# A change to a kernel

A Trainium2 kernel in raw Bass. Each change is traced through the code before it is run; then its result is given, and at the end why.

## The inputs

From the reference program:

~~~python
kernel_name = 'mk_seq_preln_d1_jaxref_r8_5f08cf'
~~~

The reference program's inputs, by name, type and shape:

~~~text
L0_attn_x: float32 [4, 1024, 128]
L0_attn_W_in: float32 [8, 16, 64]
L0_attn_conv_w: float32 [8, 32, 4]
L0_attn_conv_b: float32 [8, 32]
L0_attn_W_xp: float32 [8, 32, 33]
L0_attn_W_dt: float32 [8, 1, 32]
L0_attn_b_dt: float32 [8, 32]
L0_attn_A_log: float32 [8, 32, 16]
L0_attn_Dp: float32 [8, 32]
L0_attn_W_out: float32 [8, 32, 16]
L0_ffn_Wr: float32 [128, 8]
L0_ffn_br: float32 [8]
L0_ffn_W1: float32 [8, 128, 256]
L0_ffn_b1: float32 [8, 256]
L0_ffn_W2: float32 [8, 256, 128]
L0_ffn_b2: float32 [8, 128]
~~~

## The kernel

This version passes the check below. Parts that the changes do not touch are left out, as marked.

~~~python
from contextlib import ExitStack
import concourse.bass as bass
from concourse import mybir
F32 = mybir.dt.float32
BF16 = mybir.dt.bfloat16
ALU = mybir.AluOpType
ACT = mybir.ActivationFunctionType
AX_X = mybir.AxisListType.X
P = 128
H = 8
DH = P // H
NT, NS, NQ = 2, 4, 4
DI = NT * NS * NQ
DT = NS * NQ
N = 16
E = 8
HID = 256
TOK = 512
SEQ = 1024
TT = TOK // P
TAPS = 4
# ... lines 22 to 30 stand in the diff
K_ORD = K_HM2 + H
K_END = K_ORD + TT * E
C_CW, C_CB = 0, NT * TAPS
C_XP = C_CB + NT
C_BDT = C_XP + NT * XP
# ... lines 36 to 41 stand in the diff
    n_chunks = x.shape[0] // TOK
    n_pairs = n_chunks // 2
    ctx = ExitStack()
    with ctx:
        def sb(name, shape, dt=F32):
            return ctx.enter_context(nc.sbuf_tensor(name, shape, dt))
        def sem(name):
            return ctx.enter_context(nc.semaphore(name))
# ... lines 50 to 58 left out
        w1 = sb("w1", [P, E, HID])
        b1 = sb("b1", [P, E * 2])
        w2 = sb("w2", [P, E, 2, P])
        b2 = sb("b2", [E, P])
# ... lines 63 to 68 left out
        minus_half = sb("minus_half", [P, TT])
# ... lines 70 to 78 left out
        xc = sb("xc", [P, 2, NT, TOK])
# ... lines 80 to 82 left out
        val = sb("val", [P, 2, NT, TOK])
        pieces = sb("pieces", [P, 3, 2, NT, TOK], BF16)
# ... lines 85 to 90 left out
        yg = sb("yg", [P, NT, TOK])
        xres = sb("xres", [P, TT, P])
        x2 = sb("x2", [P, TT, P])
        st6c = sb("st6c", [P, TT, 6])
        mvc = sb("mvc", [P, TT, 2])
        varc = sb("varc", [P, TT])
        rstdc = sb("rstdc", [P, TT])
        xn2 = sb("xn2", [P, TT, P])
        xn2T = sb("xn2T", [P, TOK])
        lg = sb("lg", [P, TT, E])
# ... lines 101 to 105 left out
        both = sb("both", [P, TT, E])
        shifted = sb("shifted", [P, TT, E])
        expo = sb("expo", [P, TT, E])
        masked = sb("masked", [P, TT, E])
        total = sb("total", [P, TT])
        inv = sb("inv", [P, TT])
        gates = sb("gates", [P, TT, E])
        gT = sb("gT", [E, TOK])
        hid = sb("hid", [P, 2, 2, TOK])
        acc = sb("acc", [P, TT, P])
        ps_dt = [ctx.enter_context(nc.psum_tensor(f"ps_dt{i}", [P, TOK], F32)) for i in range(2)]
        ps_dx = [ctx.enter_context(nc.psum_tensor(f"ps_dx{i}", [P, TOK], F32)) for i in range(2)]
        ps_y = ctx.enter_context(nc.psum_tensor("ps_y", [P, TOK], F32))
        ps_a = ctx.enter_context(nc.psum_tensor("ps_a", [P, TOK], F32))
        ps_c = [ctx.enter_context(nc.psum_tensor(f"ps_c{i}", [P, TOK], F32)) for i in range(2)]
        ident = cst[:, K_ID:K_ID + P]
# ... lines 122 to 124 left out
        order = cst[:, K_ORD:K_ORD + TT * E].rearrange("p (t e) -> p t e", t=TT)
# ... lines 126 to 143 left out
        s_bc = sem("bc_ready")
        s_spa = sem("softplus_act")
        s_dt = sem("dt_ready")
        s_dx = sem("dtx_ready")
        s_pc = sem("pieces_act")
        s_re = sem("pieces_pool")
        s_sk = sem("stack_loaded")
# ... lines 151 to 163 left out
        s_st2 = sem("c_stats")
        s_rs2 = sem("c_rstd")
        s_xn2 = sem("c_normalized")
        s_t2 = sem("xn2_transposed")
        s_x2T = sem("xn2T_ready")
        s_lo = sem("router_full")
        s_rt = sem("routing_steps")
        s_ex = sem("router_exp")
# ... lines 172 to 178 stand in the diff
        s_ad = sem("expert_added")
        s_ao = sem("acc_parts")
        s_out = sem("out_stored")
        R_STEPS = 18
# ... lines 183 to 188 stand in the diff
            step(1, 0, None, 1)
            with eng.Fori(0, n_pairs - 1) as k:
                step(2 * k + 2, 2 * k + 1, 2 * k, 0)
                step(2 * k + 3, 2 * k + 2, 2 * k + 1, 1)
            step(None, n_chunks - 1, n_chunks - 2, 0)
            step(None, None, n_chunks - 1, 1)
        def nonneg(eng, s, value):
            if isinstance(value, int) and value <= 0:
                return
            eng.wait_ge(s, value)
        @block.sync
        def _(sp):
            sp.dma_start(cst[:, :], consts).then_inc(s_w1, 16)
            sp.dma_start(chn[:, :], chan).then_inc(s_w1, 16)
            sp.dma_start(win_c[:, :], w_in).then_inc(s_w1, 16)
            sp.dma_start(wdt_b[:, :], w_dt.partition_broadcast(P)).then_inc(s_w1, 16)
            sp.dma_start(alog[:, :], a_log).then_inc(s_w1, 16)
            sp.dma_start(w1[:, :, :], w_1.rearrange("e d h -> d e h")).then_inc(s_w2, 16)
            sp.dma_start(w2[:, :, :, :], w_2.rearrange("e (k h) d -> h e k d", h=P)).then_inc(s_w2, 16)
            sp.dma_start(wr[:, :], w_r).then_inc(s_w2, 16)
            sp.dma_start(br[:, :], b_r).then_inc(s_w2, 16)
            sp.dma_start(b1[:, :], b_1).then_inc(s_w2, 16)
            sp.dma_start(b2[:, :], b_2).then_inc(s_w2, 16)
            def load(dst, c, done):
                rows = x[bass.ds(c * TOK, TOK), :].rearrange("(t p) c -> p t c", p=P)
                sp.dma_start(dst[:, :, :], rows).then_inc(done, 16)
            def step(ca, cb, cc, par):
                if ca is not None:
# ... lines 217 to 225 stand in the diff
                if cc is not None:
                    sp.wait_ge(s_ad, 1 + E * (cc + 1))
                    rows = out[bass.ds(cc * TOK, TOK), :].rearrange("(t p) c -> p t c", p=P)
                    sp.dma_start(rows, acc[:, :, :]).then_inc(s_out, 16)
                    sp.wait_ge(s_out, 16 * (cc + 1))
                    if not (isinstance(cc, int) and cc == n_chunks - 1):
                        load(xres, cc + 1, s_xr)
                elif cb is not None:
# ... lines 234 to 236 left out
        def _(pool):
            def product(c, i, par):
                n = DI * c + i
                pool.wait_ge(s_h, n + 1)
                if i % NS == 0:
                    nonneg(pool, s_y, NR * c + i // NS - 1)
                if i == 0:
                    pool.wait_ge(s_bc, 2 * c + 2)
                pool.tensor_tensor(prod[:, n_mod(i), :], state[:, n_mod(i), :], bc[:, par, 1, :],
                                   ALU.mult).then_inc(s_pr, 1)
# ... lines 247 to 253 stand in the diff
                            g = i // NS
# ... lines 255 to 290 stand in the diff
                pool.tensor_tensor(yg[:, T, :], yg[:, T, :], sz[:, par, T, :], ALU.mult).then_inc(s_yg, 1)
            pool.wait_ge(s_sel, 1)
            steps(pool, step)
        @block.scalar
        def _(act):
            act.wait_ge(s_w1, 16 * SMALL)
            act.preload_act_table_set("natural_log_exp_and_others")
            act.activation(pos_a[:, :], alog[:, :], ACT.Exp).then_inc(s_apos, 1)
            def decays(c, i):
                n = DI * c + i
                T, q, s = channel(i)
                d = DT * T + NQ * s + q
                act.wait_ge(s_bdt, n + 1)
                nonneg(act, s_h, n - RING + 1)
                act.activation(decay[:, n_mod(i), :], ps_dt[i % 2][:, :], ACT.Exp,
                               scale=neg_a[:, d:d + 1]).then_inc(s_de, 1)
            def a_copy(dst, job, c, done):
                act.wait_ge(s_ta, 9 * c + job + 1)
                act.activation(dst, ps_a[:, :], ACT.Copy).then_inc(done, 1)
# ... lines 310 to 316 stand in the diff
                nonneg(act, s_dt, 2 * c + T)
                act.activation(soft[:, :], val[:, 0, T, :], ACT.Abs).then_inc(s_spa, 1)
                act.wait_ge(s_spa, 8 * c + 4 * T + 2)
                act.activation(soft[:, :], soft[:, :], ACT.Exp, scale=-1.0).then_inc(s_spa, 1)
                act.wait_ge(s_spa, 8 * c + 4 * T + 3)
                act.activation(soft[:, :], soft[:, :], ACT.Ln, bias=1.0).then_inc(s_spa, 1)
            def relu(c, e, half):
# ... lines 324 to 330 stand in the diff
                    nonneg(act, s_xn, TT * ca)
# ... lines 332 to 352 stand in the diff
                                    nonneg(act, s_yg, 2 * (ca - 1))
                                act.activation(sz[:, par, T, :], ps_a[:, :], ACT.Silu).then_inc(s_sz, 1)
# ... lines 355 to 398 stand in the diff
        def _(pe):
            pe.wait_ge(s_w1, 16 * SMALL)
            pe.wait_ge(s_sel, 1)
            pe.wait_ge(s_wmix, 1)
            def bcast(c, i, w, par):
                n = DI * c + i
                T, q, s = channel(i)
                if w == 0:
                    nonneg(pe, s_de, n - 1)
                    bank, done = ps_dt[i % 2], s_bdt
                else:
                    nonneg(pe, s_dr, n - 1)
                    bank, done = ps_dx[i % 2], s_bdx
                pe.matmul(bank[:, :], sel[:, q, :], stack[:, par, s, w, T, :],
                          start=True, stop=True).then_inc(done, 1)
            def y_group(c, g):
                q = g % NQ
                pe.wait_ge(s_pr, DI * c + NS * g + NS)
                if q == 0:
                    nonneg(pe, s_ys, 2 * c + g // NQ)
                for s in range(NS):
                    mm = pe.matmul(ps_y[32 * s:32 * s + 32, :], ysel[:, q, :], prod[:, n_mod(NS * g + s), :],
                                   start=(q == 0), stop=(q == NQ - 1))
                mm.then_inc(s_y, 1)
            def project(weights, rhs):
                for j, (a, b) in enumerate(zip(weights, rhs)):
# ... lines 425 to 552 stand in the diff
            wout2 = wout[:, :, :, :].rearrange("p t h i -> p t (h i)")
            steps(pe, step)
        @block.vector
        def _(dve):
            dve.wait_ge(s_w1, 16 * SMALL)
            dve.memset(ones[:, :], 1.0)
            dve.memset(minus_half[:, :], -0.5)
# ... lines 560 to 563 left out
            for T in range(NT):
# ... lines 565 to 568 left out
                for T2 in range(NT):
                    dve.scalar_tensor_tensor(
# ... lines 571 to 573 left out
                        op0=ALU.mult, op1=ALU.mult)
                last = dve.tensor_tensor(
                    wout[:, T, :, :],
                    chn[:, C_WO + T * DH:C_WO + (T + 1) * DH].unsqueeze(1).to_broadcast([P, H, DH]),
                    head_of_ch.unsqueeze(2).to_broadcast([P, H, DH]), ALU.mult)
            last.then_inc(s_wmix, 1)
            dve.wait_ge(s_apos, 1)
# ... lines 581 to 586 stand in the diff
                nonneg(dve, s_h, n - 3)
                dve.tensor_tensor(drive[:, i % 4, :], ps_dx[i % 2][:, :], bc[:, par, 0, :],
                                  ALU.mult).then_inc(s_dr, 1)
            def scan(c, i, par):
                n = DI * c + i
                dve.wait_ge(s_de, n + 1)
                dve.wait_ge(s_dr, n + 1)
                if i % NS == 0 and (i >= RING) == (par == 0):
# ... lines 595 to 602 left out
                dve.tensor_tensor_scan(state[:, n_mod(i), :], decay[:, n_mod(i), :], drive[:, i % 4, :],
                                       initial, ALU.mult, ALU.add).then_inc(s_h, 1)
            def carries(c, i):
                return half(c, NR) + i // NS + 1
            def half(c, per):
# ... lines 608 to 610 left out
            def stats(src, st, m, v, done, c, k):
# ... lines 612 to 617 left out
                if k == 2:
                    dve.wait_ge(done, 9 * c + 2 * TT)
                    dve.tensor_scalar(v[:, :], m[:, :, 1], EPS, None, ALU.add).then_inc(done, 1)
            def normalize(src, m, r, dst, done):
                for t in range(TT):
                    dve.tensor_scalar(dst[:, t, :], src[:, t, :], m[:, t, 0:1], r[:, t:t + 1],
                                      ALU.subtract, ALU.mult).then_inc(done, 1)
            def conv(c, k):
                for T in range(NT):
                    taps = chn[:, C_CW + TAPS * T + k:C_CW + TAPS * T + k + 1]
                    src = xin[:, T, k:k + TOK]
                    if k == 0:
                        dve.wait_ge(s_xin, 2 * c + T + 1)
                        if T == 0:
                            nonneg(dve, s_xc, 2 * c)
                        dve.tensor_scalar(cv[:, T, :], src, taps, chn[:, C_CB + T:C_CB + T + 1],
                                          ALU.mult, ALU.add).then_inc(s_cv, 1)
                    else:
                        dve.wait_ge(s_cv, 8 * c + 2 * k + T - 1)
                        dve.scalar_tensor_tensor(out=cv[:, T, :], in0=src, scalar=taps, in1=cv[:, T, :],
                                                 op0=ALU.mult, op1=ALU.add).then_inc(s_cv, 1)
            def softplus(c, T):
                dve.wait_ge(s_spa, 8 * c + 4 * T + 4)
                dve.scalar_tensor_tensor(out=val[:, 0, T, :], in0=val[:, 0, T, :], scalar=0.0, in1=soft[:, :],
                                         op0=ALU.max, op1=ALU.add).then_inc(s_dt, 1)
            def skip(c, T, par):
# ... lines 644 to 646 left out
                dve.scalar_tensor_tensor(out=yg[:, T, :], in0=xc[:, par, T, :],
                                         scalar=chn[:, C_DP + T:C_DP + T + 1], in1=ps_y[:, :],
                                         op0=ALU.mult, op1=ALU.add).then_inc(s_ys, 1)
            def over_e(ap):
                return ap.unsqueeze(2).to_broadcast([P, TT, E])
            def routing(c, k):
                base = R_STEPS * c
                if k > 0:
                    dve.wait_ge(s_rt, base + k)
                if k == 0:
                    dve.wait_ge(s_lo, c + 1)
                    op = dve.tensor_copy(lg[:, :, :], ps_c[0][:, 0:TT * E].rearrange("p (t e) -> p t e", t=TT))
                elif k == 1:
                    op = dve.tensor_reduce(top[:, 0, :], lg[:, :, :], AX_X, ALU.max)
                elif k == 2:
                    op = dve.tensor_tensor(eq[:, 0, :, :], lg[:, :, :], over_e(top[:, 0, :]), ALU.is_equal)
                elif k == 3:
                    op = dve.tensor_tensor(eq[:, 0, :, :], eq[:, 0, :, :], order, ALU.mult)
                elif k == 4:
                    op = dve.tensor_reduce(first[:, 0, :], eq[:, 0, :, :], AX_X, ALU.max)
                elif k == 5:
                    op = dve.tensor_tensor(pick[:, 0, :, :], eq[:, 0, :, :], over_e(first[:, 0, :]), ALU.is_equal)
                elif k == 6:
                    op = dve.scalar_tensor_tensor(out=lg2[:, :, :], in0=pick[:, 0, :, :], scalar=-BIG,
                                                  in1=lg[:, :, :], op0=ALU.mult, op1=ALU.add)
                elif k == 7:
                    op = dve.tensor_reduce(top[:, 1, :], lg2[:, :, :], AX_X, ALU.max)
                elif k == 8:
                    op = dve.tensor_tensor(eq[:, 1, :, :], lg2[:, :, :], over_e(top[:, 1, :]), ALU.is_equal)
                elif k == 9:
                    op = dve.tensor_tensor(eq[:, 1, :, :], eq[:, 1, :, :], order, ALU.mult)
                elif k == 10:
                    op = dve.tensor_reduce(first[:, 1, :], eq[:, 1, :, :], AX_X, ALU.max)
                elif k == 11:
                    op = dve.tensor_tensor(shifted[:, :, :], lg[:, :, :], over_e(top[:, 0, :]), ALU.subtract)
                elif k == 12:
                    op = dve.tensor_tensor(pick[:, 1, :, :], eq[:, 1, :, :], over_e(first[:, 1, :]), ALU.is_equal)
                elif k == 13:
                    op = dve.tensor_tensor(both[:, :, :], pick[:, 0, :, :], pick[:, 1, :, :], ALU.add)
                elif k == 14:
                    dve.wait_ge(s_ex, c + 1)
                    op = dve.tensor_tensor(masked[:, :, :], expo[:, :, :], both[:, :, :], ALU.mult)
                elif k == 15:
                    op = dve.tensor_reduce(total[:, :], masked[:, :, :], AX_X, ALU.add)
                elif k == 16:
                    op = dve.reciprocal(inv[:, :], total[:, :])
                elif k == 17:
                    op = dve.tensor_tensor(gates[:, :, :], masked[:, :, :], over_e(inv[:, :]), ALU.mult)
# ... lines 695 to 775 stand in the diff
                                drives(cb, i + 1, bpar)
                            if k == 1:
# ... lines 778 to 783 stand in the diff
                            fill_a(ca, i, k, par)
# ... lines 785 to 795 stand in the diff
    import numpy as np
    import concourse.bacc as bacc
    from concourse.bass_utils import run_bass_kernel_spmd
# ... lines 799 to 837 left out
~~~

## The check

Each version is built for the chip and then run in the instruction-level simulator with its race detector on. The run must end, and the outputs must be finite and agree with the reference within bounds. A version can fail by a data race, a semaphore race, a deadlock, NaN or inf, wrong values, a read of memory that it has not written, or a refusal by the build. The simulator fills memory that was never written with NaN and refuses most reads of bytes that still belong to an earlier tile.

## Change 1, to the kernel above

~~~diff
--- before.py
+++ after.py
@@ -22,9 +22,15 @@
 EPS = 1e-5
 XP = 1 + 2 * N
 RING = 8
-SHIFT = 2
 LOOK = 3
 BIG = 3.0e38
+A_STAT, A_NORM, A_TURN, A_IN, A_CONV, A_SILU = 2, 4, 5, 6, 8, 12
+A_BC, A_DT, A_SPLIT = 13, 15, 17
+C_SKIP, C_OUT, C_NORM, C_TURN, C_ROUTE, C_GATES, C_BIAS = 2, 4, 6, 7, 9, 20, 22
+Y_AT = 6
+EXPERTS_AT = 10
+UNIT, LEVEL, Y_TIME = 0.85, 1.75, 0.9
+TAKEN = {A_SILU: 2.0, A_BC: 1.7, A_BC + 1: 1.7, A_DT: 1.7, A_DT + 2: 1.7}
 K_ID, K_SEL, K_YSEL = 0, 128, 128 + NQ * P
 K_HM1 = K_YSEL + NQ * 32
 K_HM2 = K_HM1 + H
@@ -36,6 +42,20 @@
 C_DP = C_BDT + NT
 C_WO = C_DP + NT
 C_END = C_WO + NT * DH
+def expert_slots():
+    order = [("hidden", 0, 0), ("hidden", 0, 1)]
+    for e in range(E):
+        order += [("hidden", e + 1, 0)] * (e + 1 < E) + [("out", e, 0)]
+        order += [("hidden", e + 1, 1)] * (e + 1 < E) + [("out", e, 1)]
+    slots = {i: [] for i in range(DI)}
+    room, n = 0.0, 0
+    for i in range(EXPERTS_AT, DI):
+        room += LEVEL - TAKEN.get(i, 0.0) - (Y_TIME if i % NS == Y_AT % NS else 0.0)
+        while n < len(order) and (room >= UNIT or i == DI - 1):
+            slots[i].append(order[n])
+            room -= UNIT
+            n += 1
+    return slots
 def channel(i):
     return i // DT, i % DT // NS, i % NS
 def build(nc, x, consts, chan, w_in, w_dt, a_log, w_r, b_r, w_1, b_1, w_2, b_2, out):
@@ -172,7 +192,7 @@
         s_gt = sem("gates_transposed")
         s_gT = sem("gT_ready")
         s_b2 = sem("b2_full")
-        s_ai = sem("acc_started")
+        s_ai = sem("b2_added")
         s_l1 = sem("hidden_full")
         s_re1 = sem("relu_ready")
         s_l2 = sem("expert_full")
@@ -183,6 +203,7 @@
         SMALL = 5
         FFN = 6
         NR = DI // NS
+        units = expert_slots()
         block = ctx.enter_context(nc.Block())
         def steps(eng, step):
             step(0, None, None, 0)
@@ -217,9 +238,9 @@
                     nonneg(sp, s_bdx, DI * (ca - 1))
                     for piece in range(3):
                         if piece < 2:
-                            sp.wait_ge(s_pc, 4 * ca + 2 * piece + 2)
+                            sp.wait_ge(s_pc, 8 * ca + 6 + 2 * piece)
                         else:
-                            sp.wait_ge(s_re, 4 * ca + 4)
+                            sp.wait_ge(s_re, 8 * ca + 8)
                         for s in range(NS):
                             sp.dma_start(stack[32 * piece:32 * piece + 32, par, s, :, :, :],
                                          pieces[32 * s:32 * s + 32, piece, :, :, :]).then_inc(s_sk, 16)
@@ -247,7 +268,6 @@
             def step(ca, cb, cc, par):
                 bpar = 1 - par
                 for i in range(DI):
-                    j = i - SHIFT
                     if cb is not None:
                         product(cb, i, bpar)
                         if bpar == 0 and i % NS == NS - 1:
@@ -255,36 +275,37 @@
                             r = n_mod(i - NS + 1)
                             pool.tensor_copy(carry[:, NS * g:NS * g + NS],
                                              state[:, r:r + NS, TOK - 1]).then_inc(s_ca, 1)
-                        if i == 20:
+                        if i == 28:
                             gate(cb, 0, bpar)
+                    if cc is not None:
+                        if i == C_SKIP:
+                            gate(cc, 1, par)
+                        if i == C_NORM:
+                            pool.wait_ge(s_st2, 9 * cc + 9)
+                            pool.tensor_tensor(rstdc[:, :], varc[:, :], minus_half[:, :], ALU.pow).then_inc(s_rs2, 1)
                     if ca is not None:
-                        if j == 1:
+                        if i == A_STAT + 1:
                             pool.wait_ge(s_st, 9 * ca + 9)
                             pool.tensor_tensor(rstd[:, :], var[:, :], minus_half[:, :], ALU.pow).then_inc(s_rs, 1)
-                        if j == 17:
-                            pool.wait_ge(s_dt, 2 * ca + 2)
-                            nonneg(pool, s_re, 4 * ca)
-                            pool.tensor_tensor(val[:, 1, :, :], val[:, 0, :, :], xc[:, par, :, :],
-                                               ALU.mult).then_inc(s_dx, 1)
-                        if j in (18, 19):
-                            w = j - 18
-                            if w == 0:
-                                pool.wait_ge(s_dx, ca + 1)
-                            pool.wait_ge(s_pc, 4 * ca + w + 1)
-                            pool.tensor_tensor(val[:, w, :, :], val[:, w, :, :], pieces[:, 0, w, :, :],
-                                               ALU.subtract).then_inc(s_re, 1)
-                        if j in (21, 22):
-                            w = j - 21
-                            pool.wait_ge(s_re, 4 * ca + w + 1)
-                            pool.wait_ge(s_pc, 4 * ca + 2 + w + 1)
-                            pool.tensor_tensor(pieces[:, 2, w, :, :], val[:, w, :, :], pieces[:, 1, w, :, :],
-                                               ALU.subtract).then_inc(s_re, 1)
-                    if cc is not None:
-                        if i == 2:
-                            gate(cc, 1, par)
-                        if i == 6:
-                            pool.wait_ge(s_st2, 9 * cc + 9)
-                            pool.tensor_tensor(rstdc[:, :], varc[:, :], minus_half[:, :], ALU.pow).then_inc(s_rs2, 1)
+                        for T in range(NT):
+                            k = i - A_SPLIT - 5 * T
+                            if k == 0:
+                                pool.wait_ge(s_dt, 2 * ca + T + 1)
+                                pool.tensor_tensor(val[:, 1, T, :], val[:, 0, T, :], xc[:, par, T, :],
+                                                   ALU.mult).then_inc(s_dx, 1)
+                            if k in (1, 2):
+                                w = k - 1
+                                if w == 0:
+                                    pool.wait_ge(s_dx, 2 * ca + T + 1)
+                                pool.wait_ge(s_pc, 8 * ca + 4 * T + w + 1)
+                                pool.tensor_tensor(val[:, w, T, :], val[:, w, T, :], pieces[:, 0, w, T, :],
+                                                   ALU.subtract).then_inc(s_re, 1)
+                            if k in (3, 4):
+                                w = k - 3
+                                pool.wait_ge(s_re, 8 * ca + 4 * T + w + 1)
+                                pool.wait_ge(s_pc, 8 * ca + 4 * T + 2 + w + 1)
+                                pool.tensor_tensor(pieces[:, 2, w, T, :], val[:, w, T, :], pieces[:, 1, w, T, :],
+                                                   ALU.subtract).then_inc(s_re, 1)
             def gate(c, T, par):
                 pool.wait_ge(s_ys, 2 * c + T + 1)
                 pool.wait_ge(s_sz, 2 * c + 2)
@@ -310,7 +331,7 @@
             def softplus(c, T):
                 act.wait_ge(s_ta, 9 * c + 7 + T + 1)
                 if T == 0:
-                    nonneg(act, s_re, 4 * c)
+                    nonneg(act, s_re, 8 * c)
                 act.activation(val[:, 0, T, :], ps_a[:, :], ACT.Identity,
                                bias=chn[:, C_BDT + T:C_BDT + T + 1]).then_inc(s_spa, 1)
                 act.wait_ge(s_spa, 8 * c + 4 * T + 1)
@@ -324,7 +345,7 @@
                 act.wait_ge(s_l1, 2 * E * c + 2 * e + half + 1)
                 if e >= 2:
                     act.wait_ge(s_l2, E * c + e - 1)
-                act.activation(hid[:, e % 2, half, :], ps_c[l1_bank(e, half)][:, :], ACT.Relu,
+                act.activation(hid[:, e % 2, half, :], ps_c[0][:, :], ACT.Relu,
                                bias=b1[:, 2 * e + half:2 * e + half + 1]).then_inc(s_re1, 1)
             def step(ca, cb, cc, par):
                 if ca is not None:
@@ -332,21 +353,32 @@
                     rows = x[bass.ds(ca * TOK, TOK), :].rearrange("(t p) c -> p t c", p=P)
                     act.dma_start(xt[:, :, :], rows).then_inc(s_x, 16)
                 for i in range(DI):
-                    j = i - SHIFT
-                    if cb is not None:
-                        if i == 0:
-                            decays(cb, 0)
-                        if i + 1 < DI:
-                            decays(cb, i + 1)
+                    if cb is not None and i + 1 < DI:
+                        decays(cb, i + 1)
+                    if ca is not None and i == DI - 1:
+                        decays(ca, 0)
+                    if cc is not None:
+                        if i == C_TURN:
+                            act.wait_ge(s_t2, cc + 1)
+                            act.activation(xn2T[:, :], ps_c[0][:, :], ACT.Copy).then_inc(s_x2T, 1)
+                        if i == C_ROUTE + 4:
+                            act.wait_ge(s_rt, R_STEPS * cc + 12)
+                            act.activation(expo[:, :, :], shifted[:, :, :], ACT.Exp).then_inc(s_ex, 1)
+                        if i == C_GATES:
+                            act.wait_ge(s_gt, cc + 1)
+                            act.activation(gT[:, :], ps_a[0:E, :], ACT.Copy).then_inc(s_gT, 1)
+                        for kind, e, half in units[i]:
+                            if kind == "hidden":
+                                relu(cc, e, half)
                     if ca is not None:
-                        if j == 3:
+                        if i == A_TURN:
                             a_copy(xnT[:, :], 0, ca, s_xnT)
-                        if j == 4:
+                        if i == A_IN:
                             act.wait_ge(s_pad, ca + 1)
                             a_copy(xin[:, 0, TAPS - 1:], 1, ca, s_xin)
-                        if j == 5:
+                        if i == A_IN + 1:
                             a_copy(xin[:, 1, TAPS - 1:], 2, ca, s_xin)
-                        if j == 8:
+                        if i == A_SILU:
                             for T in range(NT):
                                 act.wait_ge(s_ta, 9 * ca + 3 + T + 1)
                                 if T == 0:
@@ -355,44 +387,28 @@
                                 act.wait_ge(s_cv, 8 * ca + 7 + T)
                                 act.activation(xc[:, par, T, :], cv[:, T, :], ACT.Silu).then_inc(s_xc, 1)
                             act.preload_act_table_set("natural_log_exp_and_others")
-                        if j == 10:
+                        if i == A_BC:
                             nonneg(act, s_pr, DI * (ca - 1))
                             a_copy(bc[:, par, 0, :], 5, ca, s_bc)
-                        if j == 11:
+                        if i == A_BC + 1:
                             a_copy(bc[:, par, 1, :], 6, ca, s_bc)
-                        if j == 13:
-                            softplus(ca, 0)
-                        if j == 15:
-                            softplus(ca, 1)
-                        if j in (16, 18):
-                            w = (j - 16) // 2
-                            nonneg(act, s_sk, 16 * 12 * ca)
-                            if w == 0:
-                                act.wait_ge(s_dt, 2 * ca + 2)
-                            else:
-                                act.wait_ge(s_dx, ca + 1)
-                            act.activation(pieces[:, 0, w, :, :], val[:, w, :, :], ACT.Copy).then_inc(s_pc, 1)
-                        if j in (19, 20):
-                            w = j - 19
-                            act.wait_ge(s_re, 4 * ca + w + 1)
-                            act.activation(pieces[:, 1, w, :, :], val[:, w, :, :], ACT.Copy).then_inc(s_pc, 1)
-                    if cc is not None:
-                        if i == 8:
-                            act.wait_ge(s_t2, cc + 1)
-                            act.activation(xn2T[:, :], ps_c[1][:, :], ACT.Copy).then_inc(s_x2T, 1)
-                        if i == 9:
-                            relu(cc, 0, 0)
-                        if i == 10:
-                            relu(cc, 0, 1)
-                        if i == 13:
-                            act.wait_ge(s_rt, R_STEPS * cc + 12)
-                            act.activation(expo[:, :, :], shifted[:, :, :], ACT.Exp).then_inc(s_ex, 1)
-                        if i == 15:
-                            act.wait_ge(s_gt, cc + 1)
-                            act.activation(gT[:, :], ps_c[1][0:E, :], ACT.Copy).then_inc(s_gT, 1)
-                        if 17 <= i < 31:
-                            e = 1 + (i - 17) // 2
-                            relu(cc, e, (i - 17) % 2)
+                        if i in (A_DT, A_DT + 2):
+                            softplus(ca, (i - A_DT) // 2)
+                        for T in range(NT):
+                            k = i - A_SPLIT - 5 * T
+                            if k in (0, 1):
+                                w = k
+                                if (w, T) == (0, 0):
+                                    nonneg(act, s_sk, 16 * 12 * ca)
+                                if w == 0:
+                                    act.wait_ge(s_dt, 2 * ca + T + 1)
+                                else:
+                                    act.wait_ge(s_dx, 2 * ca + T + 1)
+                                act.activation(pieces[:, 0, w, T, :], val[:, w, T, :], ACT.Copy).then_inc(s_pc, 1)
+                            if k in (2, 3):
+                                w = k - 2
+                                act.wait_ge(s_re, 8 * ca + 4 * T + w + 1)
+                                act.activation(pieces[:, 1, w, T, :], val[:, w, T, :], ACT.Copy).then_inc(s_pc, 1)
             act.wait_ge(s_aneg, 1)
             steps(act, step)
         @block.tensor
@@ -425,128 +441,121 @@
                     mm = pe.matmul(ps_a[:, :], a, b, start=(j == 0), stop=(j == len(weights) - 1))
                 mm.then_inc(s_ta, 1)
             def stage_a(c, i, par):
-                j = i - SHIFT
                 xcs = [xc[:, par, T, :] for T in range(NT)]
-                if j == 3:
+                if i == A_TURN:
                     nonneg(pe, s_spa, 8 * c)
+                    nonneg(pe, s_ai, c - 1)
                     pe.wait_ge(s_xn, TT * (c + 1))
                     for t in range(TT):
                         mm = pe.transpose(ps_a[:, t * P:(t + 1) * P], xn[:, t, :], ident)
                     mm.then_inc(s_ta, 1)
-                if j == 4:
+                if i == A_IN:
                     pe.wait_ge(s_xnT, c + 1)
                     project([win2[:, 0, :]], [xnT[:, :]])
-                if j == 5:
+                if i == A_IN + 1:
                     pe.wait_ge(s_xin, 2 * c + 1)
                     project([win2[:, 1, :]], [xnT[:, :]])
-                if j == 6:
+                if i == A_IN + 2:
                     pe.wait_ge(s_xin, 2 * c + 2)
                     project([win2[:, 2, :]], [xnT[:, :]])
-                if j == 8:
+                if i == A_SILU:
                     pe.wait_ge(s_sz, 2 * c + 1)
                     project([win2[:, 3, :]], [xnT[:, :]])
-                if j == 10:
+                if i == A_BC:
                     pe.wait_ge(s_sz, 2 * c + 2)
                     pe.wait_ge(s_xc, 2 * c + 2)
                     project([wbc2[:, 0, T, :] for T in range(NT)], xcs)
-                if j == 11:
+                if i == A_BC + 1:
                     pe.wait_ge(s_bc, 2 * c + 1)
                     project([wbc2[:, 1, T, :] for T in range(NT)], xcs)
-                if j == 12:
+                if i == A_DT:
                     pe.wait_ge(s_bc, 2 * c + 2)
                     project([wdt2[:, T, 0, :] for T in range(NT)], xcs)
-                if j == 14:
+                if i == A_DT + 2:
                     pe.wait_ge(s_spa, 8 * c + 1)
                     project([wdt2[:, T, 1, :] for T in range(NT)], xcs)
             def hidden(c, e, half):
-                bank = ps_c[l1_bank(e, half)]
-                pe.matmul(bank[:, :], w1[:, e, half * P:(half + 1) * P], xn2T[:, :],
+                if (e, half) != (0, 0):
+                    pe.wait_ge(s_re1, 2 * E * c + 2 * e + half)
+                pe.matmul(ps_c[0][:, :], w1[:, e, half * P:(half + 1) * P], xn2T[:, :],
                           start=True, stop=True).then_inc(s_l1, 1)
-            def expert_out(c, e):
-                pe.wait_ge(s_re1, 2 * E * c + 2 * e + 2)
-                bank = ps_c[l2_bank(e)]
-                for t in range(TT):
+            def expert_out(c, e, part):
+                if part == 0:
+                    pe.wait_ge(s_re1, 2 * E * c + 2 * e + 2)
+                    if e == 0:
+                        pe.wait_ge(s_rt, R_STEPS * c + 1)
+                    else:
+                        pe.wait_ge(s_ad, 1 + E * c + e)
+                for t in range(2 * part, 2 * part + 2):
                     for half in range(2):
-                        mm = pe.matmul(bank[:, t * P:(t + 1) * P], hid[:, e % 2, half, t * P:(t + 1) * P],
+                        mm = pe.matmul(ps_c[1][:, t * P:(t + 1) * P], hid[:, e % 2, half, t * P:(t + 1) * P],
                                        w2[:, e, half, :], start=(half == 0), stop=(half == 1))
-                mm.then_inc(s_l2, 1)
+                if part == 1:
+                    mm.then_inc(s_l2, 1)
             def stage_c(c, i):
-                if i == 1:
+                if i == C_SKIP - 1:
                     y_group(c, NR - 1)
-                if i == 4:
+                if i == C_OUT:
                     pe.wait_ge(s_yg, 2 * c + 2)
                     pe.wait_ge(s_ad, 1 + E * c)
                     for t in range(TT):
                         for T in range(NT):
-                            mm = pe.matmul(ps_c[0][:, t * P:(t + 1) * P], yg[:, T, t * P:(t + 1) * P],
+                            mm = pe.matmul(ps_c[1][:, t * P:(t + 1) * P], yg[:, T, t * P:(t + 1) * P],
                                            wout2[:, T, :], start=(T == 0), stop=(T == NT - 1))
                     mm.then_inc(s_op, 1)
-                if i == 7:
+                if i == C_TURN:
                     pe.wait_ge(s_xn2, TT * (c + 1))
                     for t in range(TT):
-                        mm = pe.transpose(ps_c[1][:, t * P:(t + 1) * P], xn2[:, t, :], ident)
+                        mm = pe.transpose(ps_c[0][:, t * P:(t + 1) * P], xn2[:, t, :], ident)
                     mm.then_inc(s_t2, 1)
-                if i == 8:
+                if i == C_ROUTE:
                     pe.wait_ge(s_x2T, c + 1)
                     pe.wait_ge(s_x2, c + 1)
                     if isinstance(c, int):
                         pe.wait_ge(s_w2, 16 * FFN)
                     for t in range(TT):
-                        cols = ps_c[0][:, t * E:(t + 1) * E]
+                        cols = ps_c[1][:, t * E:(t + 1) * E]
                         pe.matmul(cols, xn2T[:, t * P:(t + 1) * P], wr[:, :], start=True, stop=False)
                         mm = pe.matmul(cols, ones[:, :], br[:, :], start=False, stop=True)
                     mm.then_inc(s_lo, 1)
-                    hidden(c, 0, 0)
-                if i == 9:
-                    pe.wait_ge(s_rt, R_STEPS * c + 1)
-                    hidden(c, 0, 1)
-                if i == 14:
+                if i == C_GATES:
                     pe.wait_ge(s_rt, R_STEPS * (c + 1))
-                    pe.wait_ge(s_re1, 2 * E * c + 1)
+                    pe.wait_ge(s_spa, a_done(c, 8, 5))
                     for t in range(TT):
-                        mm = pe.matmul(ps_c[1][0:E, t * P:(t + 1) * P], gates[:, t, :], ident, start=True, stop=True)
+                        mm = pe.matmul(ps_a[0:E, t * P:(t + 1) * P], gates[:, t, :], ident, start=True, stop=True)
                     mm.then_inc(s_gt, 1)
-                if i == 15:
+                if i == C_BIAS:
                     pe.wait_ge(s_gT, c + 1)
-                    pe.wait_ge(s_re1, 2 * E * c + 2)
                     for t in range(TT):
-                        mm = pe.matmul(ps_c[0][:, t * P:(t + 1) * P], gT[:, t * P:(t + 1) * P], b2[:, :],
+                        mm = pe.matmul(ps_a[:, t * P:(t + 1) * P], gT[:, t * P:(t + 1) * P], b2[:, :],
                                        start=True, stop=True)
                     mm.then_inc(s_b2, 1)
-                if 16 <= i < 30:
-                    e = (i - 16) // 2
-                    if i % 2 == 0:
-                        if e >= 1:
-                            pe.wait_ge(s_ad, 1 + E * c + e)
-                        hidden(c, e + 1, 0)
-                        if e == 0:
-                            pe.wait_ge(s_ai, c + 1)
-                        expert_out(c, e)
-                    else:
-                        pe.wait_ge(s_re1, 2 * E * c + 2 * (e + 1) + 1)
-                        hidden(c, e + 1, 1)
-                if i == 31:
-                    pe.wait_ge(s_ad, 1 + E * c + E - 1)
-                    expert_out(c, E - 1)
+                for kind, e, half in units[i]:
+                    (hidden if kind == "hidden" else expert_out)(c, e, half)
+            def a_done(c, per, at):
+                if isinstance(c, int) and c + 2 >= n_chunks:
+                    return per * n_chunks
+                return per * (c + 2) + at
             def step(ca, cb, cc, par):
                 bpar = 1 - par
-                if cb is not None:
-                    pe.wait_ge(s_sk, 16 * 12 * (cb + 1))
-                    for i in range(LOOK):
-                        bcast(cb, i, 0, bpar)
-                    bcast(cb, 0, 1, bpar)
                 for i in range(DI):
                     if cb is not None:
                         if i + LOOK < DI:
                             bcast(cb, i + LOOK, 0, bpar)
                         if i + 1 < DI:
                             bcast(cb, i + 1, 1, bpar)
-                        if i >= 6 and (i - 6) % NS == 0:
-                            y_group(cb, (i - 6) // NS)
+                        if i >= Y_AT and (i - Y_AT) % NS == 0:
+                            y_group(cb, (i - Y_AT) // NS)
+                    if ca is not None and i + LOOK >= DI:
+                        if i + LOOK == DI:
+                            pe.wait_ge(s_sk, 16 * 12 * (ca + 1))
+                        bcast(ca, i + LOOK - DI, 0, par)
+                        if i == DI - 1:
+                            bcast(ca, 0, 1, par)
+                    if cc is not None:
+                        stage_c(cc, i)
                     if ca is not None:
                         stage_a(ca, i, par)
-                    if cc is not None:
-                        stage_c(cc, i)
             win2 = win[:, :, :].rearrange("p (m e) h -> p m (e h)", m=4)
             wbc2 = wbc[:, :, :, :, :].rearrange("p b t h n -> p b t (h n)")
             wdt2 = wdt[:, :, :, :, :].rearrange("p k t d h -> p k t (d h)")
@@ -581,6 +590,7 @@
             dve.tensor_scalar(neg_a[:, :], pos_a[:, :], -1.0, None, ALU.mult).then_inc(s_aneg, 1)
             dve.wait_ge(s_aneg, 1)
             dve.memset(both[:, :, :], 0.0).then_inc(s_ad, 1)
+            dve.memset(inv[:, :], 0.0).then_inc(s_ai, 1)
             def drives(c, i, par):
                 n = DI * c + i
                 dve.wait_ge(s_bdx, n + 1)
@@ -695,81 +705,85 @@
                 op.then_inc(s_rt, 1)
             def add_expert(c, e):
                 dve.wait_ge(s_l2, E * c + e + 1)
-                if e > 0:
+                if e == 0:
+                    dve.wait_ge(s_rt, R_STEPS * (c + 1))
+                    before = x2
+                else:
                     dve.wait_ge(s_ad, 1 + E * c + e)
-                else:
-                    dve.wait_ge(s_ai, c + 1)
-                bank = ps_c[l2_bank(e)]
+                    before = acc
+                if e == last_out(C_BIAS - 1) + 1:
+                    dve.wait_ge(s_ai, c + 2)
                 for t in range(TT):
-                    op = dve.scalar_tensor_tensor(out=acc[:, t, :], in0=bank[:, t * P:(t + 1) * P],
-                                                  scalar=gates[:, t, e:e + 1], in1=acc[:, t, :],
+                    op = dve.scalar_tensor_tensor(out=acc[:, t, :], in0=ps_c[1][:, t * P:(t + 1) * P],
+                                                  scalar=gates[:, t, e:e + 1], in1=before[:, t, :],
                                                   op0=ALU.mult, op1=ALU.add)
                 op.then_inc(s_ad, 1)
+            def add_bias(c, e):
+                dve.wait_ge(s_b2, c + 1)
+                dve.wait_ge(s_ad, 1 + E * c + e + 1)
+                dve.tensor_tensor(acc[:, :, :], ps_a[:, :].rearrange("p (t d) -> p t d", t=TT),
+                                  acc[:, :, :], ALU.add).then_inc(s_ai, 1)
+            def last_out(i):
+                return max(e for j in range(i + 1) for kind, e, half in units[j] if (kind, half) == ("out", 1))
             def fill_a(c, i, k, par):
-                j = i - SHIFT
-                if j == 0 and k == 0:
+                if i == A_STAT and k == 0:
                     dve.wait_ge(s_x, 16 * (c + 1))
                     stats(xt, st6, mv, var, s_st, c, 0)
-                if j == 0 and k == 1:
+                if i == A_STAT and k == 1:
                     stats(xt, st6, mv, var, s_st, c, 1)
-                if j == 1 and k == 0:
+                if i == A_STAT + 1 and k == 0:
                     stats(xt, st6, mv, var, s_st, c, 2)
-                if j == 2 and k == 1:
+                if i == A_NORM and k == 1:
                     dve.wait_ge(s_rs, c + 1)
                     nonneg(dve, s_ta, 9 * (c - 1) + 1)
                     normalize(xt, mv, rstd, xn, s_xn)
-                if j == 3 and k == 0:
+                if i == A_TURN and k == 0:
                     nonneg(dve, s_cv, 8 * c)
                     if par == 0:
                         dve.memset(xin[:, :, 0:TAPS - 1], 0.0).then_inc(s_pad, 1)
                     else:
                         dve.tensor_copy(xin[:, :, 0:TAPS - 1], xin[:, :, TOK:TOK + TAPS - 1]).then_inc(s_pad, 1)
-                if j in (6, 7):
-                    if j == 6 and k == 0:
+                if A_CONV <= i < A_CONV + TAPS and k == 1:
+                    if i == A_CONV:
                         dve.wait_ge(s_pad, c + 1)
-                    conv(c, 2 * (j - 6) + k)
-                if j in (14, 16) and k == 1:
-                    softplus(c, (j - 14) // 2)
+                    conv(c, i - A_CONV)
+                if i in (A_DT + 1, A_DT + 3) and k == 1:
+                    softplus(c, (i - A_DT - 1) // 2)
             def fill_c(c, i, k, par):
-                if i == 2 and k == 0:
+                if i == C_SKIP and k == 0:
                     skip(c, 1, par)
-                if i == 5:
+                if i == C_OUT + 1:
                     if k == 0:
                         dve.wait_ge(s_op, c + 1)
                         dve.wait_ge(s_xr, 16 * (c + 1))
-                        dve.tensor_tensor(x2[:, :, :], ps_c[0][:, :].rearrange("p (t d) -> p t d", t=TT),
+                        dve.tensor_tensor(x2[:, :, :], ps_c[1][:, :].rearrange("p (t d) -> p t d", t=TT),
                                           xres[:, :, :], ALU.add).then_inc(s_x2, 1)
                     else:
                         dve.wait_ge(s_x2, c + 1)
                         stats(x2, st6c, mvc, varc, s_st2, c, 0)
-                if i == 6:
+                if i == C_NORM:
                     stats(x2, st6c, mvc, varc, s_st2, c, 1 + k)
-                if i == 7 and k == 0:
+                if i == C_NORM + 1 and k == 0:
                     dve.wait_ge(s_rs2, c + 1)
                     normalize(x2, mvc, rstdc, xn2, s_xn2)
-                if 9 <= i < 9 + R_STEPS // 4:
-                    routing(c, 4 * (i - 9) + 2 * k)
-                    routing(c, 4 * (i - 9) + 2 * k + 1)
-                if i == 13:
+                if C_ROUTE <= i < C_ROUTE + R_STEPS // 4:
+                    routing(c, 4 * (i - C_ROUTE) + 2 * k)
+                    routing(c, 4 * (i - C_ROUTE) + 2 * k + 1)
+                if i == C_ROUTE + 4:
                     routing(c, 16 + k)
-                if i == 16 and k == 0:
-                    dve.wait_ge(s_b2, c + 1)
-                    dve.tensor_tensor(acc[:, :, :], ps_c[0][:, :].rearrange("p (t d) -> p t d", t=TT),
-                                      x2[:, :, :], ALU.add).then_inc(s_ai, 1)
-                if 17 <= i < 31 and i % 2 == 1 and k == 1:
-                    add_expert(c, (i - 17) // 2)
-                if i == 31 and k == 1:
-                    add_expert(c, E - 1)
+                if i == C_BIAS and k == 1:
+                    add_bias(c, last_out(C_BIAS - 1))
+                if k == 1:
+                    for kind, e, half in units[i]:
+                        if (kind, half) == ("out", 1):
+                            add_expert(c, e)
             def step(ca, cb, cc, par):
                 bpar = 1 - par
-                if cb is not None:
-                    dve.wait_ge(s_bc, 2 * cb + 1)
-                    drives(cb, 0, bpar)
                 for i in range(DI):
                     for k in range(2):
-                        if ca is not None and (i, k) == (SHIFT, 1):
+                        if ca is not None and (i, k) == (A_STAT, 1):
                             dve.wait_ge(s_st, 9 * ca + TT)
-                        if cc is not None and (i, k) == (6, 0):
+                        if cc is not None and (i, k) == (C_NORM, 0):
                             dve.wait_ge(s_st2, 9 * cc + TT)
                         if cb is not None:
                             if k == 0 and i + 1 < DI:
@@ -778,6 +792,9 @@
                                 scan(cb, i, bpar)
                                 if i == 19:
                                     skip(cb, 0, bpar)
+                        if ca is not None and (i, k) == (DI - 1, 0):
+                            dve.wait_ge(s_bc, 2 * ca + 1)
+                            drives(ca, 0, par)
                         if cc is not None:
                             fill_c(cc, i, k, par)
                         if ca is not None:
@@ -785,11 +802,6 @@
             steps(dve, step)
 def n_mod(i):
     return i % RING
-def l1_bank(e, half):
-    job = (3, 4)[half] if e == 0 else (3 * e + 4, 3 * e + 6)[half]
-    return job % 2
-def l2_bank(e):
-    return (3 * e + 8 if e < E - 1 else 28) % 2
 def kernel(L0_attn_x, L0_attn_W_in, L0_attn_conv_w, L0_attn_conv_b, L0_attn_W_xp, L0_attn_W_dt,
            L0_attn_b_dt, L0_attn_A_log, L0_attn_Dp, L0_attn_W_out, L0_ffn_Wr, L0_ffn_br, L0_ffn_W1,
            L0_ffn_b1, L0_ffn_W2, L0_ffn_b2):
~~~

### Trace

1. Hunks in order.
- Constants: `SHIFT` gives way to slot numbers `A_*`, `C_*`.
- `expert_slots()` spreads 32 expert units over slots 10 to 31.
- `s_ai` is renamed; `units` is built.
- SP: new waits on `s_pc`, `s_re`.
- Pool: the split of `val`/`pieces` runs per T (`s_dx`, `s_re`, `s_pc`); `gate(cb, 0)` moves to slot 28.
- ACT: `relu` and the `xn2T` copy read `ps_c[0]`; the `gT` copy reads `ps_a`; `decays(ca, 0)` moves to slot 31.
- PE: hidden and transposes write `ps_c[0]`; output projection, router and expert outputs write `ps_c[1]`; gate transposes and bias write `ps_a`; the first `bcast` calls move into the previous step.
- DVE: `memset(inv)` raises `s_ai`; new `add_expert`, `add_bias`; `x2` reads `ps_c[1]`; `drives(ca, 0)` at slot 31. `routing` is not in the diff.
- `l1_bank`, `l2_bank` are removed.

2. `expert_slots` by hand (h = hidden, o = out, then e and half). Slot 10: room 0.85, h00. Slot 11: 1.75, h01 and h10. Slots 12 to 16 end at -0.2, -0.15, -1.0, -0.95, 0.8. Slot 17: o00. 18: h11. 19: o01, h20. 20: o10, h21. 21: o11, h30. 22: o20. 23: h31, o21. The list goes on to 30: o51, and 31 takes h70, o60, h71, o61, o70, o71. Slots 10, 17 and 18 meet the 0.85 threshold within float rounding, and the rounding falls on the placing side. `last_out(21)` is 1.

3. Split counts. ACT increments `s_pc` at slots 17 to 20 (T=0, values 1 to 4) and 22 to 25 (T=1, values 5 to 8). Pool increments `s_re` at 18 to 21 and 23 to 26, eight per chunk, and `s_dx` twice. SP needs piece 0 of both T at `8 * ca + 6`, piece 1 at `8 * ca + 8`, piece 2 at `s_re` `8 * ca + 8`. All three match.

4. Pool lost `nonneg(pool, s_re, 4 * ca)`. Can the write of `val[:, 1, T, :]` overtake the previous chunk's readers? ACT's `nonneg(act, s_re, 8 * c)` precedes `s_spa`, DVE's `softplus` then raises `s_dt`, and pool waits on `s_dt`. That chain replaces the removed wait. `pieces` against the old stack DMAs: `nonneg(act, s_sk, 16 * 12 * ca)` precedes the first copy, and pool's writes sit behind `s_pc`.

5. Early broadcasts; is there a cycle? PE slot 29 waits `s_sk >= 192 * (ca + 1)`, which needs ACT slot 25 and pool slot 26; those need only PE slots up to 25. `bcast(ca, 2, 0)` at slot 31 waits `s_de >= 32 * ca + 1`, given by `decays(ca, 0)`, ACT's first action in slot 31, which needs PE slot 29. `drives(ca, 0)` waits `s_bdx >= 32 * ca + 1` from PE slot 31, and that matmul needs `s_dr >= 32 * ca - 1` from DVE slot 29. For ca = 0 the waits are -1, 0, 1, and only the last is issued. Every wait points backwards.

6. `ps_a`. Gate transposes of chunk c wait `s_spa >= 8 * (c + 2) + 5`, the `Identity` read of T=1 for ca = c + 2, the last stage A reader. For the two tail chunks the value is `8 * n_chunks`, which is reached. The bias matmuls wait `s_gT`. `s_ai` starts at 1 and is c + 2 after `add_bias(c)`. The next writer, `A_TURN` of chunk c + 3, waits `s_ai >= (c + 3) - 1`, the same number. This bank is guarded at each hand-over.

7. `acc`. `add_expert(c, 0)` writes `acc` from `x2` at slot 19; the previous store is behind it through `s_out`, the `xres` load and `dve.wait_ge(s_xr, ...)`. `add_bias` waits `s_ad >= 8c + 3` (expert 1 added), and `add_expert(c, 2)` waits `s_ai >= c + 2`. The store's `1 + E * (cc + 1)` therefore follows the bias.

8. `ps_c[1]`. `C_OUT` waits `s_ad >= 1 + E * c`; the router waits `s_x2`; each later expert waits `s_ad >= 1 + E * c + e`. The router now writes `cols = ps_c[1][:, t * E:(t + 1) * E]`. Who reads these logits? The only reader is step 0 of `routing`, unchanged:
`op = dve.tensor_copy(lg[:, :, :], ps_c[0][:, 0:TT * E].rearrange(...))`.
It still names `ps_c[0]`. No instruction reads the logits, and o00 overwrites them at slot 17.

9. What does `ps_c[0]` hold at that read? `pe.transpose(ps_c[0][:, t * P:(t + 1) * P], xn2[:, t, :], ident)` at slot 7 filled all 512 columns. The bytes are written and finite, so `lg` receives columns 0 to 31 of the transposed `xn2`. The gates come from the wrong numbers, for every chunk.

10. Is that read ordered against the next write of the bank? For cc = 0, cb = 1, ca = 2: DVE at slot 9, k = 0 issues `drives(1, 10)`, waits `s_lo >= 1`, then copies. PE raises `s_lo` at slot 9, and `stage_a` has nothing at 9. At slot 10 PE's waits are:
- `s_de >= 44`, from ACT's `decays(1, 11)`, which needs `s_h >= 36`.
- `s_dr >= 42`, from `drives(1, 9)` at DVE slot 8.
- `s_pr >= 40`, product 7, behind the scan of DVE slot 7.
- `nonneg(pe, s_ys, ...)` is skipped, since q = 1.
Then `hidden(0, 0, 0)` runs; `if (e, half) != (0, 0)` skips its wait, and the matmul writes all of `ps_c[0]`. Every DVE event PE has seen comes before the `lg` copy. The old `pe.wait_ge(s_rt, R_STEPS * c + 1)` guarded this bank; it now stands in `expert_out` and guards `ps_c[1]`. So a TensorE write and a VectorE read of the same bytes have no order. The Trainium skill, "PSUM — Partial Sum Buffer", states that two engines on one bank and quadrant at once are not arbitrated and raise a collision error.

11. The other hand-overs of `ps_c[0]` close. The slot 7 transposes follow `s_re1 >= 16c`, waited in `expert_out(c - 1, 7, 0)`. h00 follows the `xn2T` copy through `pe.wait_ge(s_x2T, c + 1)`. Each later hidden waits `s_re1 >= 2 * E * c + 2 * e + half`, the previous `relu`. `hid` reuse waits `s_l2 >= E * c + e - 1`.

12. `memset(inv)`: PE's wait `s_ai >= 1` at slot 5 of ca = 2 precedes `s_lo`, hence the reciprocal into `inv`. The waits inside `skip` are left out. No allocation is added, and the new operands take one PSUM input each on DVE or ACT.

13. Weighing. Two faults stem from the stale bank name in `routing`. The missing order between the `lg` copy and `hidden(0, 0, 0)` exists on every schedule and is met in the third step, during the run. The wrong gates are equally certain but show only when outputs are compared at the end. The forecast is that the race detector reports the unordered read and write of `ps_c[0]` first; wrong values would follow if it did not.

Verdict before the run: it fails with a data race (chance of passing: 2 in 100).

### Result

The version failed with a data race.

~~~text
PsumBankConflict: PSUM bank conflict (core 0): DVE READ(ps_c0) and the earlier PE WRITE(ps_c0) both use PSUM bank 6, partitions 0-31, and nothing orders them: the earlier instruction is PE instruction #190 and engine DVE is only synchronized with PE instructions through #183.
Prior Instruction I-2488 :  PE Matmult out=[dt.float32@ps_c0_set:[[512, 128], [1, 512]]] in=[dt.float32@xn2T_set:[[512, 128], [1, 512]], dt.float32@w1_set:[[2048, 128], [1, 128]]] start_tensor_calc=True stop_tensor_calc=True tile_size=(128, 128) tile_position=(0, 0)  update:S[hidden_full]++1
Current Instruction I-4324 : DVE TensorCopy wait:S[router_full]>=R[DVE_tmp_4124] out=[dt.float32@lg_set:[[32, 128], [1, 32]]] in=[dt.float32@ps_c0_set:[[512, 128], [1, 32]]]  update:S[routing_steps]++1
~~~

## Trying a fix

Steps 8 to 10 found this fault. The DVE `TensorCopy` I-4324 into `lg` is step 0 of `routing`, still reading `ps_c[0]`; the PE `Matmult` I-2488, PE instruction #190, is `hidden(0, 0, 0)`, while DVE is synchronized only through #183. The copy must read `ps_c[1]`, where the logits are.

~~~diff
--- before.py
+++ after.py
@@ -666,5 +666,5 @@
                 if k == 0:
                     dve.wait_ge(s_lo, c + 1)
-                    op = dve.tensor_copy(lg[:, :, :], ps_c[0][:, 0:TT * E].rearrange("p (t e) -> p t e", t=TT))
+                    op = dve.tensor_copy(lg[:, :, :], ps_c[1][:, 0:TT * E].rearrange("p (t e) -> p t e", t=TT))
                 elif k == 1:
                     op = dve.tensor_reduce(top[:, 0, :], lg[:, :, :], AX_X, ALU.max)
~~~

The copy now reads the router's bank after `s_lo`, and `expert_out(c, 0, 0)` waits `s_rt >= R_STEPS * c + 1` before overwriting it, so both the race and the wrong logits should go. No count, wait or allocation changes. The remaining risk is a second fault behind this one, in the hand-over of `ps_a`, the early broadcasts or a left-out line; the printed waits for these close, so a pass is expected. Chance of passing: 90 in 100.

The patched version passed the check.

The run confirms the cause: with `lg` read from `ps_c[1]` the check passes, though the patched version was not run on a chip. The patch cures the fault: it adds no wait, gives up no part of the change, and moves the copy to the bank that its `s_lo` wait and the `s_rt` wait in `expert_out` already guard. The printed code shows no other reader left on the old bank.

## Why change 1 failed

The rule comes from the Trainium skill, "PSUM — Partial Sum Buffer": a semaphore must order two engines on one bank and quadrant. Before the change the logits lay in `ps_c[0]`, and `pe.wait_ge(s_rt, R_STEPS * c + 1)` held back its next write.

A chip would give wrong results (not run). On any timing `lg` gets no logits, and by that page an overlap mostly gives the reader wrong data.

The trace in hindsight. Step 10 decided it, after step 8 found the stale bank name. Its waits 44, 36, 42 and 40 recount correctly.

Step 5 says "those need only PE slots up to 25"; the true value is 26. Pool's `product(cb, 26)` waits for `scan(cb, 26)`, which follows `drives(cb, 27)`, which needs `bcast(cb, 27, 1)` at PE slot 26. The absence of a cycle still holds.

Step 9 says that `lg` receives columns of the transposed `xn2`; that holds only when the copy comes before `hidden(c, 0, 0)`, and the message lists the hidden matmul as the prior instruction. Either way `lg` holds no logits. The second fault, wrong gates in step 9, was never seen in a run of its own; the patched version lacks it, since the same line removes both. Step 12 left the unprinted waits of `skip` open, and the pass shows no checker fault there.

To carry over. When a change reassigns PSUM banks, search the unchanged code for every reader that names the old bank. For each such read, check that it finds the intended data and that semaphores order it against every access by another engine to the same bank and quadrant.
